# A change to a kernel

A Trainium2 kernel in raw Bass. Each change is traced through the code before it is run; then its result is given, and at the end why.

## The inputs

From the reference program:

~~~python
kernel_name = 'mk_flamingo_gated_d2_seqx_r4_cf8d42'
~~~

The reference program's inputs, by name, type and shape:

~~~text
x: float32 [16, 112, 256]
ctx_1024: float32 [16, 375, 256]
mask_BxS2_bk0: bool [16, 375]
g_xattn: float32 [2]
g_ffn: float32 [2]
L0_xattn_kv_gate: float32 []
L0_xattn_gamma_media: float32 [256]
L0_xattn_beta_media: float32 [256]
L0_xattn_gamma_lat: float32 [256]
L0_xattn_beta_lat: float32 [256]
L0_xattn_Wq: float32 [256, 512]
L0_xattn_Wk: float32 [256, 512]
L0_xattn_Wv: float32 [256, 512]
L0_xattn_Wout: float32 [512, 256]
L0_ffn_gate_w: float32 [8, 256]
L0_ffn_w1: float32 [8, 512, 256]
L0_ffn_w2: float32 [8, 256, 512]
L0_ffn_w3: float32 [8, 512, 256]
L1_xattn_g1: float32 [256]
L1_xattn_b1: float32 [256]
L1_xattn_g2: float32 [256]
L1_xattn_b2: float32 [256]
L1_xattn_Wq: float32 [256, 1024]
L1_xattn_Wkv: float32 [256, 2048]
L1_xattn_Wout: float32 [1024, 256]
L1_ffn_w1: float32 [1024, 256]
L1_ffn_conv_w: float32 [1024, 1, 3]
L1_ffn_conv_b: float32 [1024]
L1_ffn_w2: float32 [256, 1024]
~~~

## The kernel

This version passes the check below. Parts that the changes do not touch are left out, as marked.

~~~python
from contextlib import ExitStack
import concourse.bass as bass
from concourse import mybir
F32 = mybir.dt.float32
F16 = mybir.dt.float16
BF16 = mybir.dt.bfloat16
U8 = mybir.dt.uint8
I32 = mybir.dt.int32
ALU = mybir.AluOpType
ACT = mybir.ActivationFunctionType
AX = mybir.AxisListType
NSEQ, TOK, DIM = 16, 112, 256
CTX = 375
CT, CP = 3, 125
KEYS = TOK + CTX
KW = 488
KB = 2
HD = 64
EXPERTS, EB = 8, 4
FB = 8
CHUNK = 512
WSCALE = 64.0
LN_EPS = 1e-5
MASKED = 1e30
ROUND = 12582912.0
# ... lines 26 to 35 left out
V_GAMMA, V_BETA, V_GLAT, V_BLAT = 0, 2, 4, 6
V_CONVW, V_CONVB = 16, 16 + 3 * FB
NVEC = V_CONVB + FB
V_GATED = NVEC
A_STEPS = 4 * NSEQ
PAIRS = A_STEPS + 8 * NSEQ
FIRST_STEP, LAST_STEP = -9, PAIRS + 21
PT_BUFS = 5
BATCHES = ((0, 6), (6, 16))
TILES = tuple((2 * TOK * (b - a) + EXPERTS * 127) // 128 for a, b in BATCHES)
SCATTERS = (3, 4)
XR_SLOTS = 10
def is_pair(j):
    return 0 <= j < PAIRS
def layer_of(j):
    return 0 if j < A_STEPS else 1
def seq_of(j):
    return j // 4 if j < A_STEPS else (j - A_STEPS) // 8
def seq_of_group(g):
    return g if g < NSEQ else (g - NSEQ) // 2
def start_b(n):
    return A_STEPS + 8 * n
def batch_of(n):
    return 0 if n < BATCHES[0][1] else 1
def routed(b):
    return 4 * (BATCHES[b][1] - 1) + 10
def scatters(b):
    n0, n1 = BATCHES[b]
# ... lines 64 to 66 left out
def tile(b, i):
    return i + (TILES[0] if b else 0)
def micro(j):
    found = [None, None, None]
    for b in range(2):
        i = j - first_tile_step(b)
        if 0 <= i < TILES[b]:
            found[0], found[2] = ("up", b, i, 0), ("up", b, i, 1)
        if 0 <= i - 1 < TILES[b]:
            found[1] = ("down", b, i - 1)
    return found
def slack(g):
# ... lines 79 to 84 stand in the diff
    tasks = []
    for n in range(NSEQ):
        if j == 4 * n + 10 + slack(n):
            tasks.append(("m_gate", n))
        if j == 4 * n + 9 + slack(n):
            tasks.append(("m_turn", n))
    for g in range(PAIRS // 4):
        if j == 4 * g + 6 + slack(g):
            tasks.append(("o_turn", g))
# ... lines 94 to 100 stand in the diff
            tasks.append(("route", b))
    if j == WSUM_STEP:
        tasks.append(("wsum", 0))
    return tasks
def late(j):
    tasks = []
    for n in range(NSEQ):
        if j == 4 * n - 8:
            tasks.append(("p_turn", n, 0))
        if j == 4 * n - 7:
# ... lines 111 to 126 stand in the diff
WSUM_STEP = 31
FFN_SUM_STEP, FFN_STEP = 26, 32
L1_STEP = 41
# ... lines 130 to 135 left out
def ordinals():
    x0, x1 = [], []
    for j in range(FIRST_STEP, LAST_STEP + 1):
        if is_pair(j + 2):
            x0.append(("q", j + 2))
        for t in early(j):
            (x0 if t[0] in X0_TASKS else x1).append(t)
# ... lines 143 to 166 left out
def build(nc, x_in, ctx_in, mask_in, weights_in, ffn_in, vectors_in, router_in, gates_in, out):
    with ExitStack() as stack:
# ... lines 169 to 172 left out
        def sem(name):
            return stack.enter_context(nc.semaphore(name))
# ... lines 175 to 179 left out
        xs = [dram(f"moe_rows_{b}", (128 * TILES[b], 2 * DIM), F16) for b in range(2)]
# ... lines 181 to 188 left out
        vec = sb("vectors", [128, NVEC + 2 * KB])
        gates = sb("gates", [128, 5])
        tgate = sb("tanh_gates", [128, 4])
        tgs = sb("tanh_gates_unscaled", [128, 4])
# ... lines 193 to 195 left out
        before = sb("earlier_token", [128, 128], F16)
# ... lines 197 to 209 left out
        X = sb("x", [TOK, NSEQ, DIM])
# ... lines 211 to 225 left out
        ctxb = sb("context", [128, 2, CT, DIM])
# ... lines 227 to 236 left out
        xr = sb("moe_rows", [128, XR_SLOTS, 2 * DIM], F16)
# ... lines 238 to 257 left out
        hacts = [flat[:, 0:FB * TOK].rearrange("p (b t) -> p b t", b=FB) for flat in (late0, ctx_flat)]
        hpads = [late0[:, 896 + 456 * j:896 + 456 * (j + 1)].rearrange("p (b t) -> p b t", b=4)
                 for j in range(2)]
        q2T = ctx_flat[:, 896:896 + 448].bitcast(F16).rearrange("p (k t) -> p k t", k=FB)
        rate = late0[:, 1808:1808 + TOK]
        rate2 = ctx_flat[:, 1344:1344 + TOK]
        fs = late0[0:TOK, 1920:1928]
        xnf = late1[0:TOK, 0:DIM]
        xqh = late1[0:TOK, 256:256 + DIM // 2].bitcast(F16)
        xqT = late1[:, 384:384 + TOK].bitcast(F16).rearrange("p (k t) -> p k t", k=KB)
        side = late1[:, 1024:1024 + 4 * TOK].rearrange("p (m t) -> p m t", m=4)
        yg = late1[0:TOK, 512:512 + 2 * DIM].rearrange("p (a d) -> p a d", a=2)
        bS = [ps("bank_scores_0"), ps("bank_scores_1")]
        bR = [ps(f"bank_ring_{i}") for i in range(RING)]
        bO, bX0, bX1 = ps("bank_out"), ps("bank_x0"), ps("bank_x1")
        bX1h = bX1[:].bitcast(F16)
        pool_own = sem("pool_own")
# ... lines 275 to 281 stand in the diff
        ex_hi, ex_split = sem("ex_hi"), sem("ex_split")
# ... lines 283 to 289 stand in the diff
        ctx_hi = {0: sem("ctx_hi_A"), 1: sem("ctx_hi_B")}
        ctx_lo = {0: sem("ctx_lo_A"), 1: sem("ctx_lo_B")}
        lat_hi = {0: sem("lat_hi_A"), 1: sem("lat_hi_B")}
# ... lines 293 to 314 left out
        y_stored = [sem("y_stored_0"), sem("y_stored_1")]
        gathered, combined = sem("gathered"), sem("combined")
# ... lines 317 to 322 stand in the diff
            at = (2 * chunk + part) * CHUNK + col
            return W[:, at:at + n]
# ... lines 325 to 341 left out
        def out_chunk(g):
            return L0_O if g < NSEQ else L1_O + 2 * ((g - NSEQ) % 2)
        def latent_vec(c, kb):
            return vec[:, c + kb:c + kb + 1], vec[:, c + KB + kb:c + KB + kb + 1]
        def turns_done(u):
            return 16 * (u // PT_BUFS + 1)
        block = stack.enter_context(nc.Block())
        STEPS = range(FIRST_STEP, LAST_STEP + 8)
# ... lines 350 to 362 stand in the diff
            def load_rows(b, i):
                t = tile(b, i)
                if i == 0:
                    sp.wait_ge(scattered[b], 16 * len(scatters(b)))
                if t >= 2:
                    sp.wait_ge(up_ready, 2 * (t - 2) + 2)
                sp.dma_start_transpose(xT[:, t % 2], xs[b][128 * i:128 * i + 128, :])\
                    .then_inc(xt_loaded[t % 2], 16)
            def load_expert(b, i, part):
                t = tile(b, i)
                if i == 0 and part == 0:
                    sp.wait_ge(slots_ready, b + 1)
                    sp.wait_ge(ex_stored[0], 32 * 4)
                    sp.wait_ge(ex_stored[1], 32 * 4)
                e = sp.value_load(ids[b][0:1, i:i + 1], min_val=0, max_val=EXPERTS - 1)
                if part == 0:
                    if t >= 2:
                        sp.wait_ge(up_ready, 2 * (t - 2) + 2)
                    sp.dma_start(eup[:, t % 2], up_dram[e]).then_inc(up_loaded[t % 2], 16)
                else:
                    if t >= 2:
                        sp.wait_ge(x0_filled, X0_AT[("down",) + ((b, i - 2) if i >= 2 else (0, TILES[0] - 2 + i))])
                    sp.dma_start(edown[:, t % 2], down_dram[e]).then_inc(down_loaded[t % 2], 16)
            def store_result(b, i):
                t = tile(b, i)
                sp.wait_ge(x0_drained, X0_AT[("down", b, i)])
                sp.dma_start(ys[b][128 * i:128 * i + 128, :], yo[:, t % 2]).then_inc(y_stored[t % 2], 16)
            def turn_probs(u):
                if u >= PT_BUFS:
                    sp.wait_ge(values_summed, u - PT_BUFS + 1)
                else:
                    sp.wait_ge(zeros_set, 1)
                sp.wait_ge(probs_split, u + 1)
# ... lines 396 to 398 left out
            for j in STEPS:
                if (j - 3) % 4 == 0 and 0 < (j + 5) // 4 < NSEQ:
                    load_mask(0, (j + 5) // 4)
                for n in range(NSEQ):
                    if j == start_b(n) - 6:
                        load_mask(1, n)
                for b in range(2):
# ... lines 406 to 411 left out
                    if 0 <= i + 1 < TILES[b]:
                        load_rows(b, i + 1)
                    if 2 <= i + 1 < TILES[b]:
                        load_expert(b, i + 1, 0)
# ... lines 416 to 422 stand in the diff
                    for u in (2 * j, 2 * j + 1):
                        turn_probs(u)
                for b in range(2):
                    i = j - first_tile_step(b)
                    if 0 <= i - 1 < TILES[b]:
                        store_result(b, i - 1)
            sp.wait_ge(stored, 16 * NSEQ)
        @block.gpsimd
        def _(pool):
# ... lines 432 to 463 left out
            def rstd(stage, n, cols):
# ... lines 465 to 470 left out
            def split_context(n, kb, layer):
                pool.wait_ge(x1_drained, X1_AT[("p_turn", n, kb)])
                if n == 0 and kb == 0:
                    pool.wait_ge(vectors_loaded, 48)
                c = 8 * layer + kb
                after(pool.tensor_scalar(aff[:, 0:CTX], rawT[:, kb], vec[:, c + V_GAMMA:c + V_GAMMA + 1],
                                         vec[:, c + V_BETA:c + V_BETA + 1], ALU.mult, ALU.add))
                pool.wait_ge(ctx_hi[layer], 2 * n + kb + 1)
                pool.tensor_tensor(kv[layer][:, n % 2, kb, 1, TOK:KEYS], aff[:, 0:CTX],
                                   kv[layer][:, n % 2, kb, 0, TOK:KEYS], ALU.subtract)\
                    .then_inc(ctx_lo[layer], 1)
                pool.wait_ge(ctx_lo[layer], 2 * n + kb + 1)
            def split_latents(layer, n):
                pool.wait_ge(x1_drained, X1_AT[("bp"[layer == 0] + "_lat", n)])
                if layer == 0:
                    places = [(latq[:, n % 2, :, 1], latq[:, n % 2, :, 0], V_GLAT),
                              (kv[0][:, n % 2, :, 1, 0:TOK], kv[0][:, n % 2, :, 0, 0:TOK], V_GATED)]
                    if n == 0:
                        pool.wait_ge(gates_scaled, 1)
                else:
                    places = [(kv[1][:, n % 2, :, 1, 0:TOK], kv[1][:, n % 2, :, 0, 0:TOK], 8 + V_GLAT)]
                for i, (_, _, c) in enumerate(places):
                    for kb in range(KB):
                        scale, shift = latent_vec(c, kb)
                        last = pool.tensor_scalar(affl[:, i, kb], latT[:, kb], scale, shift, ALU.mult, ALU.add)
                after(last)
                pool.wait_ge(lat_hi[layer], n + 1)
                for i, (lo, hi, _) in enumerate(places):
                    last = pool.tensor_tensor(lo, affl[:, i], hi, ALU.subtract)
                after(last)
                a, b = (MASKED, 0.0) if layer == 0 else (-MASKED, MASKED)
                if n >= 2 or layer:
                    used = 2 * (4 * (n - 2) + 4) if layer == 0 else 2 * max(A_STEPS, start_b(n - 1))
                    if layer and n < 2:
                        used = 2 * (A_STEPS - 4 * (1 - n))
                    pool.wait_ge(scores_masked, used)
                pool.wait_ge(mask_loaded, 16 * (layer * NSEQ + n + 1))
                pool.tensor_scalar(mask[:, n % 2, TOK:KEYS], mask8[:], a, b, ALU.mult, ALU.add)\
                    .then_inc(kv_ready[layer], 1)
            def split_row(n):
                pool.wait_ge(row_hi, n + 1)
                slot = n % XR_SLOTS
                pool.tensor_tensor(xr[0:TOK, slot, DIM:2 * DIM], xnm[:], xr[0:TOK, slot, 0:DIM],
                                   ALU.subtract).then_inc(row_ready, 1)
            def split_probs(u):
                pool.wait_ge(probs_ready, u + 1)
                pool.tensor_tensor(PR[:, u % 4, 1, 0:KEYS], S[:, u % 4, 0:KEYS],
                                   PR[:, u % 4, 0, 0:KEYS], ALU.subtract).then_inc(probs_split, 1)
            def split_hidden(b, i, half):
# ... lines 520 to 522 left out
                if t >= 2:
                    pool.wait_ge(x0_filled, X0_AT[("down",) + ((b, i - 2) if i >= 2 else (0, TILES[0] - 2 + i))])
                pool.wait_ge(gated, h + 1)
                after(pool.tensor_copy(aT[:, t % 2, 0, 2 * half:2 * half + 2], f))
                pool.tensor_tensor(aT[:, t % 2, 1, 2 * half:2 * half + 2], f,
                                   aT[:, t % 2, 0, 2 * half:2 * half + 2], ALU.subtract).then_inc(act_split, 1)
# ... lines 529 to 535 stand in the diff
                    xr[0:TOK, n % XR_SLOTS], None).then_inc(scattered[b], 16)
            def gather(n):
                b = batch_of(n)
                if n == 0:
                    pool.wait_ge(l1_split, L1_CHUNKS)
                if n == BATCHES[b][0]:
                    last = tile(b, TILES[b] - 1)
# ... lines 543 to 550 left out
            def conv_sides(n, j):
                pool.wait_ge(conv_begun, 2 * n + j + 1)
                if n or j:
                    pool.wait_ge(conv_done, 2 * n + j)
                for tap in (1, 2):
                    c = V_CONVW + FB * tap + 4 * j
                    w_tap = vec[:, c:c + 4].rearrange("p (m o) -> p m o", o=1).to_broadcast([128, 4, TOK])
                    after(pool.tensor_tensor(side, hpads[j][:, :, tap:tap + TOK], w_tap, ALU.mult))
                    last = pool.tensor_tensor(hacts[n % 2][:, 4 * j:4 * j + 4, :], hacts[n % 2][:, 4 * j:4 * j + 4, :],
                                              side, ALU.add)
                    if tap == 1:
                        after(last)
                last.then_inc(conv_done, 1)
            def f_scale(n, j):
                h = hacts[n % 2][:, 4 * j:4 * j + 4, :]
                pool.wait_ge(x1_drained, X1_AT[("f_rate", n)])
                after(pool.tensor_tensor(h, h, rate2.rearrange("p (o t) -> p o t", o=1).to_broadcast([128, 4, TOK]),
# ... lines 568 to 574 stand in the diff
                    if j == p_step(n, -8, -10):
                        rstd("P", n, CT + 1)
                    if j == 4 * n + 8 + slack(n):
# ... lines 578 to 584 stand in the diff
                        split_row(t[1])
# ... lines 586 to 623 stand in the diff
            def load_raw(r, at, n, src, col):
                act_e.dma_start(raw[:, at, 0:n * CHUNK], src[:, col * CHUNK:(col + n) * CHUNK])\
                    .then_inc(raw_loaded[at], 16)
# ... lines 627 to 629 left out
            act_e.activation(tgate[:], gates[:, 0:4], ACT.Tanh).then_inc(gates_ready, 1)
            def load_context(n):
                if n >= 2:
                    act_e.wait_ge(x1_filled, X1_AT[("p_turn", n - 2, 1)])
                act_e.dma_start(ctxb[0:CP, n % 2], ctx_in[n].rearrange("(t p) d -> p t d", p=CP))\
                    .then_inc(ctx_loaded[n % 2], 16)
# ... lines 636 to 638 left out
            def reload_context(n):
                if n < 2:
                    act_e.wait_ge(spilled[n % 2], 16 * (NSEQ // 2))
                else:
# ... lines 643 to 657 stand in the diff
                    act_e.dma_start(up_dram[e], eup[:, e % 2]).then_inc(ex_stored[e % 2], 16)
                    act_e.dma_start(down_dram[e], edown[:, e % 2]).then_inc(ex_stored[e % 2], 16)
                    if e + 2 < EXPERTS:
# ... lines 661 to 671 left out
            def round_chunk(c):
                if c % 4 == 0:
                    act_e.wait_ge(raw_loaded[c // 4], 16)
                act_e.activation(w(c, 0, 0, CHUNK), raw4(c), ACT.Copy, scale=WSCALE).then_inc(l0_hi, 1)
            def round_expert(c):
# ... lines 677 to 681 left out
                act_e.activation(expert_half(c, 0), expert_raw(c), ACT.Copy, scale=WSCALE).then_inc(ex_hi, 1)
            def round_l1_chunk(c):
                if c % 4 == 0:
                    act_e.wait_ge(raw_loaded[c // 4 % 2], 16 * (7 + c // 8))
                act_e.activation(w(L0_CHUNKS + c, 0, 0, CHUNK), raw4(c), ACT.Copy, scale=WSCALE).then_inc(l1_hi, 1)
# ... lines 687 to 710 left out
            def round_v(j):
# ... lines 712 to 714 left out
                act_e.activation(vN[:, j % 2, 0], bank("v", j)[:].rearrange("p (t d) -> p t d", t=4), ACT.Copy,
                                 scale=1 / WSCALE).then_inc(v_hi, 1)
# ... lines 717 to 723 left out
            def copy_result(b, i):
                t = tile(b, i)
                act_e.wait_ge(x0_filled, X0_AT[("down", b, i)])
                if t >= 2:
                    act_e.wait_ge(y_stored[t % 2], 16 * (t // 2))
                act_e.activation(yo[:, t % 2], bX0[:, 0:DIM], ACT.Copy).then_inc(x0_drained, 1)
            def part(task):
                name, n = task[0], task[1]
                if name == "p_turn":
# ... lines 733 to 736 left out
                    act_e.activation(kv[1][:, n % 2, kb, 0, TOK:KEYS], rawT[:, kb], ACT.Identity,
                                     scale=vec[:, 8 + kb + V_GAMMA:9 + kb + V_GAMMA],
                                     bias=vec[:, 8 + kb + V_BETA:9 + kb + V_BETA]).then_inc(ctx_hi[1], 1)
                elif name == "b_lat":
# ... lines 741 to 743 left out
                    for kb in range(KB):
                        scale, shift = latent_vec(8 + V_GLAT, kb)
                        last = act_e.activation(kv[1][:, n % 2, kb, 0, 0:TOK], latT[:, kb], ACT.Identity,
                                                scale=scale, bias=shift)
                    last.then_inc(lat_hi[1], 1)
                elif name == "o_turn":
                    act_e.wait_ge(x1_filled, X1_AT[task])
                    act_e.activation(oT[:, 0], bX1[:, 0:4 * TOK].rearrange("p (m t) -> p m t", m=4),
                                     ACT.Copy).then_inc(o_hi, 1)
# ... lines 753 to 760 stand in the diff
                elif name == "f_up":
                    conv(n, task[2])
            def round_context(n):
                if n >= 2:
                    act_e.wait_ge(v_ready, 4 * (n - 1))
                for kb in range(KB):
                    act_e.wait_ge(x1_drained, X1_AT[("p_turn", n, kb)])
                    act_e.activation(kv[0][:, n % 2, kb, 0, TOK:KEYS], rawT[:, kb], ACT.Identity,
                                     scale=vec[:, kb + V_GAMMA:kb + V_GAMMA + 1],
                                     bias=vec[:, kb + V_BETA:kb + V_BETA + 1]).then_inc(ctx_hi[0], 1)
            def round_latents(n):
                act_e.wait_ge(x1_drained, X1_AT[("p_lat", n)])
                if n == 0:
                    act_e.wait_ge(gates_scaled, 1)
                for dst, c in ((latq[:, n % 2], V_GLAT), (kv[0][:, n % 2, :, :, 0:TOK], V_GATED)):
                    for kb in range(KB):
                        scale, shift = latent_vec(c, kb)
                        last = act_e.activation(dst[:, kb, 0], latT[:, kb], ACT.Identity, scale=scale, bias=shift)
                last.then_inc(lat_hi[0], 1)
            def conv(n, j):
                act_e.wait_ge(x1_drained, X1_AT[("f_up", n, j)])
                for i in range(4):
                    b = 4 * j + i
                    last = act_e.activation(hacts[n % 2][:, b, :], hpads[j][:, i, 0:TOK], ACT.Identity,
                                            scale=vec[:, V_CONVW + b:V_CONVW + b + 1],
# ... lines 786 to 798 stand in the diff
                if (j + 2) % 4 == 0 and 0 <= (j + 2) // 4 < NSEQ:
                    spill_context((j + 2) // 4)
                for n in range(NSEQ):
# ... lines 802 to 825 left out
                for t in late(j - 1):
                    part(t)
                if halves_in_step(j):
# ... lines 829 to 840 stand in the diff
                    round_l1_chunk(c)
                for b in range(2):
                    if j == routed(b) + 2:
                        act_e.wait_ge(route_shifted, b + 1)
                        nb = BATCHES[b][1] - BATCHES[b][0]
# ... lines 846 to 851 left out
        def _(pe):
            pe.wait_ge(consts_set, 1)
            pe.wait_ge(zeros_set, 1)
# ... lines 855 to 915 left out
            def sum_values(j):
                pe.wait_ge(v_split, j + 1)
                for h in range(2):
# ... lines 919 to 924 left out
                    for t in range(4):
                        for a, b in PASSES:
                            at = TOK * (4 * a + t)
# ... lines 928 to 931 left out
            def up(b, i, half):
# ... lines 933 to 939 left out
                for q in range(4):
                    mat, m = q // 2, 2 * half + q % 2
                    k = 0
                    for kb in range(KB):
                        for a, c in PASSES:
                            at = (2 * (2 * mat + kb) + a) * CHUNK + 128 * m
# ... lines 946 to 949 left out
            def down(b, i):
                t = tile(b, i)
                pe.wait_ge(x0_drained, X0_AT[("down", b, i)] - 1)
# ... lines 953 to 955 left out
                for m in range(EB):
                    for a, c in PASSES:
                        at = (2 * (m // 2) + c) * CHUNK + DIM * (m % 2)
# ... lines 959 to 967 left out
            def part(task):
# ... lines 969 to 1038 left out
                elif name == "f_up":
                    j = task[2]
                    for i in range(4):
                        for kb in range(KB):
# ... lines 1043 to 1046 left out
                elif name == "f_max":
                    j = task[2]
                    pe.wait_ge(ffn_act, 2 * n + j + 1)
                    for i in range(4):
                        last = pe.transpose(bX1[0:TOK, 128 * i:128 * i + 128], hacts[n % 2][:, 4 * j + i, :], idf[:])
                    last.then_inc(x1_filled, 1)
                elif name == "f_rate":
                    pe.wait_ge(rate_ready, n + 1)
                    pe.matmul(bX1[:, 0:TOK], fs[:, 6:7].to_broadcast([TOK, 128]), idf[0:TOK, 0:TOK],
# ... lines 1056 to 1061 stand in the diff
                    last.then_inc(x1_filled, 1)
            for j in STEPS:
                if j == 0:
# ... lines 1065 to 1093 left out
        def _(dve):
            dve.memset(PR[:, :, :, KEYS:512], 0.0)
            for t in PT:
                dve.memset(t[:, 8 * TOK:8 * TOK + 16], 0.0)
# ... lines 1098 to 1111 stand in the diff
                                         ALU.subtract).then_inc(l0_split, 1)
            def split_expert(c):
                dve.wait_ge(ex_hi, c + 1)
                dve.scalar_tensor_tensor(expert_half(c, 1), expert_raw(c), WSCALE, expert_half(c, 0), ALU.mult,
                                         ALU.subtract).then_inc(ex_split, 1)
            def split_l1_chunk(c):
                dve.wait_ge(l1_hi, c + 1)
                dve.scalar_tensor_tensor(w(L0_CHUNKS + c, 1, 0, CHUNK), raw4(c), WSCALE,
                                         w(L0_CHUNKS + c, 0, 0, CHUNK), ALU.mult, ALU.subtract)\
                    .then_inc(l1_split, 1)
            def quantise_ffn_weights(j):
                for c in range(2 * (j - FFN_SUM_STEP), 2 * (j - FFN_SUM_STEP) + 2):
                    if 0 <= c < 8:
                        if c % 4 == 0:
                            dve.wait_ge(raw_loaded[c // 4], 16 * 6)
                        last = dve.tensor_reduce(wabs[:, c:c + 1], raw4(c), AX.X, ALU.add,
# ... lines 1128 to 1133 left out
                if 0 <= i < 8:
                    chunk, at = raw4(i), i * CHUNK
# ... lines 1136 to 1139 left out
                    dve.tensor_scalar(wffn[:, at:at + CHUNK], chunk, 1.0, None, ALU.min).then_inc(ffn_rounded, 1)
# ... lines 1141 to 1149 left out
            def split_q(j):
                dve.wait_ge(q_hi, j + 1)
                dve.scalar_tensor_tensor(qT[:, j % 2, 1, :], bX0[:, 0:TOK], -0.125 / WSCALE, qT[:, j % 2, 0, :],
                                         ALU.mult, ALU.subtract).then_inc(x0_drained, 1)
            def split_k(j):
                dve.wait_ge(k_hi, j + 1)
                dve.scalar_tensor_tensor(kT[:, j % 2, 1, :], bank("k", j)[:, 0:KW], 1 / WSCALE, kT[:, j % 2, 0, :],
                                         ALU.mult, ALU.subtract).then_inc(k_split, 1)
            def split_v(j):
                dve.wait_ge(v_hi, j + 1)
                dve.scalar_tensor_tensor(vN[:, j % 2, 1].rearrange("p t d -> p (t d)"), bank("v", j)[:], 1 / WSCALE,
                                         vN[:, j % 2, 0].rearrange("p t d -> p (t d)"),
                                         ALU.mult, ALU.subtract).then_inc(v_split, 1)
            def norm_out(g):
# ... lines 1164 to 1168 left out
                dve.tensor_tensor(wide[:].rearrange("p (h d) -> p h d", h=8),
                                  bO[0:TOK, :].rearrange("p (h d) -> p h d", h=8),
                                  rinv[:].rearrange("p (h o) -> p h o", o=1).to_broadcast([TOK, 8, HD]),
                                  ALU.mult).then_inc(out_normed, 1)
            def stats(stage, n):
                at = 4 + "MBF".index(stage)
                dve.bn_stats(bn[0:TOK, at, :], X[:, n])
                dve.drain()
                dve.bn_aggr(mv[stage][0:TOK, 0, :], bn[0:TOK, at, :]).then_inc(stats_ready[stage], 1)
            def p_norm_context(n):
                dve.wait_ge(ctx_loaded[n % 2], 16 * (n // 2 + 1))
# ... lines 1180 to 1187 stand in the diff
                    dve.bn_aggr(mv["P"][0:CP, t, :], bn[0:CP, t, :])
                dve.bn_aggr(mv["P"][0:TOK, CT, :], bn[0:TOK, CT, :]).then_inc(stats_ready["P"], 1)
            def p_apply(n):
                dve.wait_ge(rstd_ready["P"], n + 1)
                r = rs["P"]
                for t in range(CT):
                    last = dve.tensor_scalar(ctxb[0:CP, n % 2, t, :], ctxb[0:CP, n % 2, t, :],
                                             mv["P"][0:CP, t, 0:1], r[0:CP, t:t + 1], ALU.subtract, ALU.mult)
                last.then_inc(ctx_normed, 1)
                if n:
                    dve.wait_ge(x1_filled, X1_AT[("p_lat", n - 1)])
                dve.tensor_scalar(xn[:], X[:, n], mv["P"][0:TOK, CT, 0:1], r[0:TOK, CT:CT + 1],
                                  ALU.subtract, ALU.mult).then_inc(lat_normed, 1)
            def apply_x(stage, n, dst):
                dve.wait_ge(rstd_ready[stage], n + 1)
                return dve.tensor_scalar(dst, X[:, n], mv[stage][0:TOK, 0, 0:1], rs[stage][0:TOK, 0:1],
# ... lines 1204 to 1209 left out
            def b_apply(n):
                dve.wait_ge(x1_filled, X1_AT[("b_lat", n - 1) if n else ("p_lat", NSEQ - 1)])
# ... lines 1212 to 1222 left out
            def choose_experts(b, i):
# ... lines 1224 to 1250 left out
                else:
                    dve.tensor_tensor(sel[:, 0:nb], one[0], one[1], ALU.add).then_inc(chosen, 1)
# ... lines 1253 to 1320 left out
            def f_scale_rows(n):
# ... lines 1322 to 1325 left out
                dve.tensor_reduce(fs[:, 0:1], xnf, AX.X, ALU.max, apply_absolute_value=True)
# ... lines 1327 to 1332 left out
                dve.tensor_scalar(fs[:, 1:2], fs[:, 1:2], QMAX, None, ALU.mult)
                dve.drain()
            def f_round_rows(n):
# ... lines 1336 to 1341 stand in the diff
                                         hacts[n % 2][:, 4 * j:4 * j + 4, :], ALU.add, ALU.mult).then_inc(ffn_act, 1)
                dve.drain()
            def part(task):
# ... lines 1345 to 1349 left out
                if name == "p_turn":
# ... lines 1351 to 1355 left out
                elif name in ("p_lat", "b_lat"):
                    layer = int(name == "b_lat")
                    if n or layer:
                        dve.wait_ge(kv_ready[layer if n else 0], n if n else NSEQ)
                    dve.tensor_copy(latT[:], bX1[:, 0:KB * TOK].rearrange("p (k t) -> p k t", k=KB))\
                        .then_inc(x1_drained, 1)
                elif name == "o_turn":
                    dve.wait_ge(o_hi, n + 1)
                    dve.tensor_tensor(oT[:, 1], bX1[:, 0:4 * TOK].rearrange("p (m t) -> p m t", m=4),
                                      oT[:, 0], ALU.subtract).then_inc(x1_drained, 1)
                elif name == "o_proj":
                    i = seq_of_group(n)
                    g = 0 if n < NSEQ else 1
                    dve.scalar_tensor_tensor(X[:, i], bX1[0:TOK, 0:DIM], tgs[0:TOK, g:g + 1], X[:, i],
                                             ALU.mult, ALU.add).then_inc(x1_drained, 1)
# ... lines 1371 to 1385 left out
                elif name == "f_turn":
                    dve.tensor_copy(xqT, bX1h[:, 0:KB * TOK].rearrange("p (k t) -> p k t", k=KB))
                    dve.tensor_copy(rate, bX1[:, 256:256 + TOK]).then_inc(x1_drained, 1)
# ... lines 1389 to 1409 left out
                elif name == "f_rate":
                    dve.tensor_copy(rate2, bX1[:, 0:TOK]).then_inc(x1_drained, 1)
# ... lines 1412 to 1417 left out
            for j in STEPS:
# ... lines 1419 to 1429 left out
                if is_pair(j + 2):
                    split_q(j + 2)
# ... lines 1432 to 1462 stand in the diff
                for c in l1_chunk(j - 1):
                    split_l1_chunk(c)
# ... lines 1465 to 1468 left out
                for n in range(NSEQ):
                    if j == 4 * n + 7 + slack(n):
                        stats("M", n)
# ... lines 1472 to 1489 left out
def kernel(x, ctx_1024, mask_BxS2_bk0, g_xattn, g_ffn, L0_xattn_kv_gate, L0_xattn_gamma_media,
# ... lines 1491 to 1498 left out
    def rows(m):
# ... lines 1500 to 1520 left out
    gates = np.concatenate([arr(g_xattn), arr(g_ffn), arr(L0_xattn_kv_gate).reshape(1)]).reshape(1, 5)
# ... lines 1522 to 1534 left out
~~~

## The check

Each version is built for the chip and then run in the instruction-level simulator with its race detector on. The run must end, and the outputs must be finite and agree with the reference within bounds. A version can fail by a data race, a semaphore race, a deadlock, NaN or inf, wrong values, a read of memory that it has not written, or a refusal by the build. The simulator fills memory that was never written with NaN and refuses most reads of bytes that still belong to an earlier tile. The race detector takes semaphore waits and drains, with what follows from them, as order. Queue order serves between TensorE's matmuls and transposes, except in the row-tile case below; on another engine it does not order a compute instruction's write after an earlier compute instruction's read, whatever the distance. It also counts as data races, when nothing orders them, two engines on one PSUM bank and 32-partition quadrant, reads included; two matmuls from different row tiles of one tiling mode into one bank and quadrant; and two Pool instructions in which different Q7 cores both read or both write the same 16 partitions, the cores being counted from each operand's start partition. A wait on an engine's compute instruction covers its earlier compute instructions. Most reads of SBUF or PSUM bytes last written under another tensor's name are refused, padding included.

## Change 1, to the kernel above

~~~diff
--- before.py
+++ after.py
@@ -79,6 +79,15 @@
     return 0 if g in (BATCHES[0][1] - 1, BATCHES[1][1] - 1) else 1
 def combine_step(n):
     return start_b(n) - (6 if n in (BATCHES[0][0], BATCHES[1][0]) else 7)
+F_STEPS = {"stats": 13, "rstd": 14, "rows": 15, "round": 16, "turn": 16, "up0": 17, "up1": 18, "sides0": 19,
+           "sides1": 20, "tanh0": 19, "tanh1": 20, "act0": 20, "act1": 21, "max0": 20, "max1": 21, "rate": 22,
+           "scale0": 23, "scale1": 24, "down": 26, "store": 27}
+LAST_HALF = (NSEQ - 1, 1)
+F_QUICK = {"stats": 13, "rstd": 13, "rows": 13, "round": 13, "turn": 13, "up0": 14, "up1": 15, "sides0": 16,
+           "sides1": 17, "tanh0": 16, "tanh1": 17, "act0": 17, "act1": 18, "max0": 17, "max1": 18, "rate": 19,
+           "scale0": 20, "scale1": 21, "down": 22, "store": 23}
+def f_step(n, name):
+    return start_b(n) + (F_QUICK if n >= NSEQ - 2 else F_STEPS)[name]
 def p_step(n, first, at):
     return max(4 * n + at, first)
 def early(j):
@@ -94,7 +103,7 @@
         if j == 4 * g + 7 + slack(g):
             tasks.append(("o_proj", g))
     for n in range(NSEQ):
-        if j == start_b(n) + 26:
+        if j == f_step(n, "down"):
             tasks.append(("f_down", n))
     for b in range(2):
         if j == routed(b) + 2:
@@ -111,16 +120,17 @@
             tasks.append(("p_turn", n, 1))
         if j == 4 * n - 6:
             tasks.append(("p_lat", n))
-        at = j - start_b(n)
-        if at == -5:
+        if j == start_b(n) - 5:
             tasks.append(("b_lat", n))
-        if at == 16:
+        if j == f_step(n, "turn"):
             tasks.append(("f_turn", n))
-        if at in (17, 18):
-            tasks.append(("f_up", n, at - 17))
-        if at in (20, 21):
-            tasks.append(("f_max", n, at - 20))
-        if at == 22:
+        for i in range(2):
+            if j == f_step(n, f"up{i}"):
+                tasks.append(("f_up", n, i))
+        for i in range(2):
+            if j == f_step(n, f"max{i}"):
+                tasks.append(("f_max", n, i))
+        if j == f_step(n, "rate"):
             tasks.append(("f_rate", n))
     return tasks
 EXPERT_STEP = 1
@@ -275,7 +285,7 @@
         consts_set, zeros_set = sem("consts_set"), sem("zeros_set")
         vectors_loaded = sem("vectors_loaded")
         gates_ready, gates_scaled = sem("gates_ready"), sem("gates_scaled")
-        x_loaded, mask_loaded = sem("x_loaded"), sem("mask_loaded")
+        x_loaded, mask_loaded = [sem(f"x_loaded_{i}") for i in range(3)], sem("mask_loaded")
         ctx_loaded = [sem("ctx_loaded_0"), sem("ctx_loaded_1")]
         raw_loaded = [sem("raw_loaded_0"), sem("raw_loaded_1")]
         l0_hi, l0_split = sem("l0_hi"), sem("l0_split")
@@ -283,7 +293,6 @@
         l1_hi, l1_split = sem("l1_hi"), sem("l1_split")
         ex_stored = [sem("ex_stored_0"), sem("ex_stored_1")]
         wsum_ready, wsum_spread, ffn_rounded = sem("wsum_ready"), sem("wsum_spread"), sem("ffn_rounded")
-        rows_zeroed = sem("rows_zeroed")
         stats_ready = {s: sem(f"stats_ready_{s}") for s in "PBMF"}
         rstd_ready = {s: sem(f"rstd_ready_{s}") for s in "PBMF"}
         ctx_normed, lat_normed = sem("ctx_normed"), sem("lat_normed")
@@ -317,6 +326,7 @@
         xq_ready = sem("xq_ready")
         conv_begun, conv_done, ffn_tanh, ffn_act = (
             sem("conv_begun"), sem("conv_done"), sem("ffn_tanh"), sem("ffn_act"))
+        conv_last, q2_last = sem("conv_last"), sem("q2_last")
         rate_ready, q2_ready, out_ready, stored = (
             sem("rate_ready"), sem("q2_ready"), sem("out_ready"), sem("stored"))
         def w(chunk, part, col, n):
@@ -350,13 +360,14 @@
         @block.sync
         def _(sp):
             sp.dma_start(ctxb[0:CP, 0], ctx_in[0].rearrange("(t p) d -> p t d", p=CP)).then_inc(ctx_loaded[0], 16)
-            sp.dma_start(X[:, 0], x_in[0]).then_inc(x_loaded, 16)
+            sp.dma_start(X[:, 0], x_in[0]).then_inc(x_loaded[0], 16)
             sp.dma_start(vec[:, 0:NVEC], vectors_in).then_inc(vectors_loaded, 16)
             sp.dma_start(gates[:], gates_in.to_broadcast([128, 5])).then_inc(vectors_loaded, 16)
             sp.dma_start(router[:], router_in).then_inc(vectors_loaded, 16)
             sp.dma_start(mask8[:], mask_in[0].to_broadcast([TOK, CTX])).then_inc(mask_loaded, 16)
-            sp.wait_ge(x_loaded, 16)
-            sp.dma_start(X[:, 1:NSEQ], x_in[1:NSEQ].rearrange("n t d -> t n d")).then_inc(x_loaded, 16)
+            sp.dma_start(ctxb[0:CP, 1], ctx_in[1].rearrange("(t p) d -> p t d", p=CP)).then_inc(ctx_loaded[1], 16)
+            sp.dma_start(X[:, 1], x_in[1]).then_inc(x_loaded[1], 16)
+            sp.dma_start(X[:, 2:NSEQ], x_in[2:NSEQ].rearrange("n t d -> t n d")).then_inc(x_loaded[2], 16)
             def load_mask(layer, n):
                 sp.wait_ge(kv_ready[layer if n else 0], n if n or not layer else NSEQ)
                 sp.dma_start(mask8[:], mask_in[n].to_broadcast([TOK, CTX])).then_inc(mask_loaded, 16)
@@ -416,7 +427,7 @@
                     if 2 <= i < TILES[b]:
                         load_expert(b, i, 1)
                 for n in range(NSEQ):
-                    if j == start_b(n) + 27:
+                    if j == f_step(n, "store"):
                         sp.wait_ge(out_ready, n + 1)
                         sp.dma_start(out[n], X[:, n]).then_inc(stored, 16)
                 if is_pair(j):
@@ -529,7 +540,6 @@
             def scatter(b, n, k):
                 if (n, k) == scatters(b)[0]:
                     pool.wait_ge(slots_ready, b + 1)
-                    pool.wait_ge(rows_zeroed, 32)
                 pool.wait_ge(row_ready, n + 1)
                 pool.indirect_dma_start(
                     xs[b], bass.IndirectOffsetOnAxis(ap=idx[:, k, n:n + 1], axis=0),
@@ -568,7 +578,8 @@
                                          ALU.mult))
                 after(pool.tensor_scalar(h, h, ROUND, None, ALU.add))
             def f_round(n):
-                pool.tensor_scalar(q2T, hacts[n % 2], ROUND, None, ALU.subtract).then_inc(q2_ready, 1)
+                m = slice(0, FB if n < NSEQ - 1 else FB // 2)
+                pool.tensor_scalar(q2T[:, m], hacts[n % 2][:, m], ROUND, None, ALU.subtract).then_inc(q2_ready, 1)
             pool.wait_ge(zeros_set, 1)
             for j in STEPS:
                 for n in range(NSEQ):
@@ -578,7 +589,7 @@
                         rstd("M", n, 1)
                     if j == start_b(n) - 5:
                         rstd("B", n, 1)
-                    if j == start_b(n) + 14:
+                    if j == f_step(n, "rstd"):
                         rstd("F", n, 1)
                 for t in early(j - 1):
                     if t[0] == "m_turn":
@@ -586,38 +597,45 @@
                 m = micro(j - 1)[2]
                 if m:
                     split_hidden(m[1], m[2], m[3])
-                if (j + 3) % 4 == 0 and 0 <= (j + 3) // 4 < NSEQ:
+                if (j + 4) % 4 == 0 and 0 < (j + 4) // 4 < NSEQ:
+                    split_context((j + 4) // 4, 0, 0)
+                if j == -5:
+                    split_context(0, 0, 0)
+                    split_context(0, 1, 0)
+                    split_latents(0, 0)
+                    split_context(0, 0, 1)
+                    split_context(0, 1, 1)
+                if (j + 3) % 4 == 0 and 0 < (j + 3) // 4 < NSEQ:
                     split_latents(0, (j + 3) // 4)
                 for t in late(j - 2):
-                    if t[0] == "p_turn":
+                    if t[0] == "p_turn" and t[1]:
                         split_context(t[1], t[2], 1)
                     if t[0] == "b_lat":
                         split_latents(1, t[1])
                 for n in range(NSEQ):
-                    at = j - start_b(n)
-                    if at in (19, 20):
-                        conv_sides(n, at - 19)
-                    if at in (23, 24):
-                        f_scale(n, at - 23)
-                    if at == 24:
-                        f_round(n)
+                    for i in range(2):
+                        if (n, i) != LAST_HALF and j == f_step(n, f"sides{i}"):
+                            conv_sides(n, i)
+                    for i in range(2):
+                        if (n, i) != LAST_HALF and j == f_step(n, f"scale{i}"):
+                            f_scale(n, i)
+                            if i == 1 or n == NSEQ - 1:
+                                f_round(n)
                 if is_pair(j):
                     split_probs(2 * j)
                 m = micro(j)[0]
                 if m:
                     split_hidden(m[1], m[2], m[3])
-                if (j + 4) % 4 == 0 and 0 <= (j + 4) // 4 < NSEQ:
-                    split_context((j + 4) // 4, 0, 0)
+                if (j + 4) % 4 == 0 and 0 < (j + 4) // 4 < NSEQ:
+                    split_context((j + 4) // 4, 1, 0)
                 if is_pair(j):
                     split_probs(2 * j + 1)
-                if (j + 4) % 4 == 0 and 0 <= (j + 4) // 4 < NSEQ:
-                    split_context((j + 4) // 4, 1, 0)
                 for b in range(2):
                     first = SCATTERS[b] * (j - routed(b) - 3)
                     for n, k in scatters(b)[max(first, 0):max(first + SCATTERS[b], 0)]:
                         scatter(b, n, k)
                 for n in range(NSEQ):
-                    if j == combine_step(n) - 1:
+                    if j == combine_step(n) - (1 if n in (BATCHES[0][0], BATCHES[1][0]) else 2):
                         gather(n)
         @block.scalar
         def _(act_e):
@@ -643,15 +661,10 @@
                     act_e.wait_ge(v_ready, start_b(n - 1))
                 act_e.dma_start(kv[1][:, n % 2, :, :, TOK:KEYS], kv_dram[n]).then_inc(kvb_loaded[n % 2], 16)
             def load_weights(j):
-                if j == 0:
+                if j == -3:
                     act_e.wait_ge(l0_split, L0_CHUNKS)
                     load_raw(2, 0, 6, weights_in, L0_CHUNKS)
                     load_raw(3, 1, 6, weights_in, L0_CHUNKS + MOE_CHUNKS)
-                    act_e.wait_ge(zeros_set, 1)
-                    for b in range(2):
-                        act_e.dma_start(xs[b].rearrange("(t p) c -> p t c", p=128),
-                                        xr[:, XR_SLOTS - 1:XR_SLOTS, :].to_broadcast([128, TILES[b], 2 * DIM]))\
-                            .then_inc(rows_zeroed, 16)
                 e = (j - 1 - EXPERT_STEP) // 3 - 1
                 if (j - 1 - EXPERT_STEP) % 3 == 0 and 0 <= e < EXPERTS:
                     act_e.wait_ge(ex_split, MOE_CHUNKS * (e + 1))
@@ -753,8 +766,6 @@
                 elif name == "m_turn":
                     slot = n % XR_SLOTS
                     act_e.wait_ge(m_normed, n + 1)
-                    if n == XR_SLOTS - 1:
-                        act_e.wait_ge(rows_zeroed, 32)
                     if n >= XR_SLOTS:
                         act_e.wait_ge(scattered[0], 16 * len(scatters(0)))
                     act_e.activation(xr[0:TOK, slot, 0:DIM], xnm[:], ACT.Copy).then_inc(row_hi, 1)
@@ -786,13 +797,14 @@
                                             bias=vec[:, V_CONVB + b:V_CONVB + b + 1])
                 last.then_inc(conv_begun, 1)
             def conv_tanh(n, j):
-                act_e.wait_ge(conv_done, 2 * n + j + 1)
+                if (n, j) == LAST_HALF:
+                    act_e.wait_ge(conv_last, 1)
+                else:
+                    act_e.wait_ge(conv_done, 2 * n + j + 1)
                 act_e.activation(hpads[j][:, :, 1:TOK + 1], hacts[n % 2][:, 4 * j:4 * j + 4, :], ACT.Tanh, scale=0.5)\
                     .then_inc(ffn_tanh, 1)
             act_e.wait_ge(zeros_set, 1)
             for j in STEPS:
-                if j == FIRST_STEP:
-                    load_context(1)
                 for n in range(2, NSEQ):
                     if j == max(4 * n - 14, FIRST_STEP + 1):
                         load_context(n)
@@ -829,12 +841,14 @@
                     round_v(j)
                 if m[1]:
                     copy_result(m[1][1], m[1][2])
+                if (j + 5) % 4 == 0 and 0 <= (j + 5) // 4 < NSEQ:
+                    round_context((j + 5) // 4)
                 if (j + 4) % 4 == 0 and 0 <= (j + 4) // 4 < NSEQ:
-                    round_context((j + 4) // 4)
                     round_latents((j + 4) // 4)
                 for n in range(NSEQ):
-                    if j - start_b(n) in (19, 20):
-                        conv_tanh(n, j - start_b(n) - 19)
+                    for i in range(2):
+                        if j == f_step(n, f"tanh{i}"):
+                            conv_tanh(n, i)
                 for c in expert_chunks(j):
                     round_expert(c)
                 for c in l1_chunk(j):
@@ -1056,6 +1070,8 @@
                               start=True, stop=True).then_inc(x1_filled, 1)
                 elif name == "f_down":
                     pe.wait_ge(q2_ready, n + 1)
+                    if n == NSEQ - 1:
+                        pe.wait_ge(q2_last, 1)
                     for b in range(FB):
                         last = pe.matmul(bX1[0:TOK, 0:DIM], q2T[:, b, :], w_down[:, b, :],
                                          start=b == 0, stop=b == FB - 1)
@@ -1098,14 +1114,14 @@
             for t in (kv[0], kv[1]):
                 for i in range(2):
                     dve.memset(t[:, i, :, :, KEYS:512], 0.0)
-            dve.memset(xr[:, XR_SLOTS - 1], 0.0)
             dve.memset(mask[:, :, 0:TOK], 0.0).then_inc(zeros_set, 1)
-            dve.wait_ge(gates_ready, 1)
             dve.wait_ge(consts_set, 1)
-            dve.tensor_scalar(tgs[:], tgate[:], 1 / WSCALE, None, ALU.mult)
-            dve.tensor_scalar(vec[:, V_GATED:V_GATED + 2 * KB], vec[:, V_GLAT:V_GLAT + 2 * KB], gates[:, 4:5],
-                              None, ALU.mult).then_inc(gates_scaled, 1)
-            dve.drain()
+            def scale_gates():
+                dve.wait_ge(gates_ready, 1)
+                dve.tensor_scalar(tgs[:], tgate[:], 1 / WSCALE, None, ALU.mult)
+                dve.tensor_scalar(vec[:, V_GATED:V_GATED + 2 * KB], vec[:, V_GLAT:V_GLAT + 2 * KB], gates[:, 4:5],
+                                  None, ALU.mult).then_inc(gates_scaled, 1)
+                dve.drain()
             def split_chunk(c):
                 dve.wait_ge(l0_hi, c + 1)
                 dve.scalar_tensor_tensor(w(c, 1, 0, CHUNK), raw4(c), WSCALE, w(c, 0, 0, CHUNK), ALU.mult,
@@ -1180,8 +1196,8 @@
                 for t in range(CT):
                     dve.bn_stats(bn[0:CP, t, :], ctxb[0:CP, n % 2, t, :])
             def p_norm_rest(n):
-                if n < 2:
-                    dve.wait_ge(x_loaded, 16 * (n + 1))
+                if n < 3:
+                    dve.wait_ge(x_loaded[n], 16)
                 dve.bn_stats(bn[0:TOK, CT, :], X[:, n])
                 dve.drain()
                 for t in range(CT):
@@ -1336,6 +1352,24 @@
                 dve.tensor_scalar(xnf, xnf, fs[:, 1:2], ROUND, ALU.mult, ALU.add)
                 dve.drain()
                 dve.tensor_scalar(xqh, xnf, ROUND, None, ALU.subtract).then_inc(xq_ready, 1)
+            def conv_sides(n, j):
+                dve.wait_ge(conv_begun, 2 * n + j + 1)
+                for tap in (1, 2):
+                    if tap == 2:
+                        dve.drain()
+                    for i in range(4):
+                        b = 4 * j + i
+                        c = V_CONVW + FB * tap + b
+                        last = dve.scalar_tensor_tensor(hacts[n % 2][:, b, :], hpads[j][:, i, tap:tap + TOK],
+                                                        vec[:, c:c + 1], hacts[n % 2][:, b, :], ALU.mult, ALU.add)
+                last.then_inc(conv_last, 1)
+            def f_scale(n, j):
+                h = hacts[n % 2][:, 4 * j:4 * j + 4, :]
+                dve.tensor_tensor(h, h, rate2.rearrange("p (o t) -> p o t", o=1).to_broadcast([128, 4, TOK]), ALU.mult)
+                dve.drain()
+                dve.tensor_scalar(h, h, ROUND, None, ALU.add)
+                dve.drain()
+                dve.tensor_scalar(q2T[:, 4 * j:4 * j + 4], h, ROUND, None, ALU.subtract).then_inc(q2_last, 1)
             def f_act(n, j):
                 dve.wait_ge(ffn_tanh, 2 * n + j + 1)
                 dve.scalar_tensor_tensor(hacts[n % 2][:, 4 * j:4 * j + 4, :], hpads[j][:, :, 1:TOK + 1], 1.0,
@@ -1432,31 +1466,38 @@
                 if is_pair(j - 1) and not halves_in_step(j - 1):
                     split_v(j - 1)
                 for n in range(NSEQ):
+                    if j == p_step(n, -8, -9):
+                        p_apply(n)
+                if j == -8:
+                    scale_gates()
+                for n in range(NSEQ):
                     if j == p_step(n, -9, -12):
                         p_norm_context(n)
                     if j == p_step(n, -9, -11):
                         p_norm_rest(n)
-                    if j == p_step(n, -8, -9):
-                        p_apply(n)
-                if -9 <= j < -7:
-                    for c in range(4 * (j + 9), 4 * (j + 10)):
+                if -6 <= j < -4:
+                    for c in range(4 * (j + 6), 4 * (j + 7)):
                         split_chunk(c)
                 for n in range(NSEQ):
-                    at = j - start_b(n)
                     if j == combine_step(n):
                         combine(n)
-                    if at == -6:
+                    if j == start_b(n) - 6:
                         stats("B", n)
-                    if at == -5:
+                    if j == start_b(n) - 5:
                         b_apply(n)
-                    if at == 13:
+                    if j == f_step(n, "stats"):
                         stats("F", n)
-                    if at == 15:
+                    if j == f_step(n, "rows"):
                         f_scale_rows(n)
-                    if at == 16:
+                    if j == f_step(n, "round"):
                         f_round_rows(n)
-                    if at in (20, 21):
-                        f_act(n, at - 20)
+                    if (n, 1) == LAST_HALF and j == f_step(n, "sides1"):
+                        conv_sides(n, 1)
+                    for i in range(2):
+                        if j == f_step(n, f"act{i}"):
+                            f_act(n, i)
+                    if (n, 1) == LAST_HALF and j == f_step(n, "scale0"):
+                        f_scale(n, 1)
                 for c in expert_chunks(j - 1):
                     split_expert(c)
                 quantise_ffn_weights(j)
~~~

### Trace

1. Hunks in order:
- `F_STEPS`, `F_QUICK`, `f_step` and `LAST_HALF` retime the FFN stages; sequences 14 and 15 run quicker.
- `early` and `late` use `f_step`, so the bX1 ordinals move.
- `x_loaded` becomes three semaphores, `rows_zeroed` goes, and `conv_last` and `q2_last` arrive.
- SP loads ctxb slot 1, `X[:, 1]` and `X[:, 2:NSEQ]` up front. Output stores are retimed.
- `scatter` loses `wait_ge(rows_zeroed, 32)`.
- Pool `f_round` is halved for n=15. The order of Pool context splits changes, and gathers are retimed.
- ACT `load_weights` moves to j=-3 and loses the two DMAs that filled `xs[0]` and `xs[1]`.
- `m_turn` loses a wait, `conv_tanh` gains `conv_last`, and `round_context` comes one step earlier.
- PE `f_down` waits on `q2_last` for n=15.
- DVE loses the memset of `xr[:, XR_SLOTS - 1]`. `scale_gates` becomes a function, and DVE gets its own `conv_sides` and `f_scale`. `p_apply` and `split_chunk` move.

2. Input loads. DVE waits `x_loaded[0]`, `[1]`, `[2]` at 16 for n=0, 1, 2. Each semaphore has one DMA, so no partial counts mix. n=3 and later follow the n=2 wait on the same engine. ctxb slot 1 has one load, and `ctx_loaded[1]` reaches 16 as `16 * (n // 2 + 1)` asks for n=1. Slot 0 for n=2 still waits `p_turn` (0, 1). These hold.

3. Gate scaling. `scale_gates()` runs on DVE at j=-8, after `p_apply(0)`, which needs neither `tgs` nor the gated vectors. It waits `gates_ready`, which ACT raises before its step loop. The first consumers of the gated vectors are `split_latents(0, 0)` at Pool j=-5 and `round_latents(0)` at ACT j=-4, and both wait `gates_scaled` at 1. No cycle appears here.

4. p stages on DVE. Rest(0) is at -9, apply(0) at -8, context(1) at -8, rest(1) at -7 and apply(1) at -5. Could apply(0) read statistics already overwritten? `mv["P"]` is written in rest(1), one step later and after its drain. Pool `rstd` for n=1 waits stats from after apply(0), so `rs` is safe as well.

5. Pool start. At j=-5 the order is layer 0 kb 0, layer 0 kb 1, latents, layer 1 kb 0, layer 1 kb 1. `ctx_hi[1]` comes from ACT's `p_turn` parts at tasks -8 and -7; `ctx_hi[0]` comes from `round_context(0)`, now at j=-5. Each count is 1 then 2, matching `2 * n + kb + 1`. The old order put layer 1 first. Does the DVE rewrite of `rawT` for n=1 wait for the layer 1 reads? Its waits are in left-out lines (1351 to 1355), so this stays open without a verdict.

6. Weights. `split_chunk` for chunks 0 to 7 is now at j=-6 and -5, and `load_weights` waits `l0_split` at j=-3. The ACT steps issuing `round_chunk` are left out. The printed order is consistent: splits come before the wait that needs them.

7. Removed zero fill. First, what went with it: Pool's scatter wait, ACT's `zeros_set` wait in `load_weights`, ACT's `m_turn` wait at n=9, and the memset of slot 9. Slot 9 is now first written by ACT's `row_hi` copy and Pool's `split_row`, on partitions 0 to 111; scatters read `xr[0:TOK, ...]`, the same partitions. So `xr` itself is sound.

8. Who writes `xs` now? `xs` is a DRAM tensor `moe_rows_b` of `128 * TILES[b]` rows. For b=0, 6 sequences × 112 tokens × 2 choices = 1344 rows. `TILES[0]` = (1344 + 1016) // 128 = 18, so the tensor has 2304 rows. For b=1, 10 × 112 × 2 = 2240 rows, and `TILES[1]` = 3256 // 128 = 25, giving 3200 rows. The printed writers after the change are the scatters alone: 12 scatters of 112 rows for b=0, 20 for b=1. Even with all indices distinct, at least 960 rows of batch 0 and 960 of batch 1 are never written.

9. Are they read? `load_rows(b, i)` issues `sp.dma_start_transpose(xT[:, t % 2], xs[b][128 * i:128 * i + 128, :])`, always 128 whole rows. `0 <= i + 1 < TILES[b]` in the SP loop goes through every tile up to 17 and 24. The count is static, so no routing result skips a tile: batch 0 reads all 2304 rows. Each 128-row tile that has padding brings unwritten bytes. The old fill `xr[:, XR_SLOTS - 1:XR_SLOTS, :].to_broadcast([128, TILES[b], 2 * DIM])` covered exactly this, and nothing in the diff replaces it.

10. Would the padding be harmless numerically? A padding row becomes a column of `xT`, then a column of the hidden tile, then a row of `yo`; matmul contraction runs over features, so real tokens stay apart. Gathers presumably fetch only routed rows. Final outputs might therefore be finite, but the read itself is of memory never written, which the check refuses. The defect is met at the first tile with padding.

11. Quick FFN. start_b(13, 14, 15) = 168, 176, 184. n=13: max1 189, rate 190, scale 191 and 192, down 194. n=14: rows, round and turn 189, up 190 and 191, max 193 and 194, rate 195, scale 196 and 197, down 198. n=15: turn 197, up 198 and 199, max 201 and 202, rate 203, scale 204, down 206, store 207; LAST_STEP is 213. q2T for n=14 is written after `f_rate` (14) is drained, whose ordinal is past `f_down` (13), so that reuse is ordered. The `fs` columns used by the max stages are largely left out.

12. Last half. `conv_done` reaches 31 from Pool; the DVE half raises `conv_last` to 1, and ACT waits accordingly. `q2_ready` reaches 16 from Pool's half and `q2_last` reaches 1. DVE's `conv_sides(15, 1)` waits `conv_begun` 32, with a drain between taps. DVE's `f_scale(15, 1)` reads `rate2`, which DVE's own `f_rate` part writes by `tensor_copy(rate2, ...)`. The Pool version waits `x1_drained`; the DVE version has no leading wait or drain. The Trainium skill's Vector page says program order alone does not make such a read safe. A drain may stand in left-out lines, so this is a possible race, late in the run at step 204.

13. Weighing. Certain on every schedule: the transposing loads read at least 960 unwritten rows of `moe_rows_0`, long before step 204. Possible and later: the `rate2` race; possible too, but earlier: the unseen `rawT` wait. The forecast is an early stop on an uninitialised read; NaN on the way is the nearest alternative label.

Verdict before the run: it reads memory that it has not written, or goes out of bounds (chance of passing: 12 in 100).

### Result

The version produced NaN or inf.

~~~text
NonfiniteError: moe_rows_0 has 46080 nan elements, 70.3125%
~~~

## Trying a fix

Steps 8 and 9 found this fault. The message counts 46080 NaN elements of `moe_rows_0`; at 70.3125% the range read holds 65536, one 128-row load of 512 columns, so 90 rows are unwritten. The zero fill must return, ordered before the scatters and before slot 9 is reused.

~~~diff
--- before.py
+++ after.py
@@ -294,4 +294,5 @@
         ex_stored = [sem("ex_stored_0"), sem("ex_stored_1")]
         wsum_ready, wsum_spread, ffn_rounded = sem("wsum_ready"), sem("wsum_spread"), sem("ffn_rounded")
+        rows_zeroed = sem("rows_zeroed")
         stats_ready = {s: sem(f"stats_ready_{s}") for s in "PBMF"}
         rstd_ready = {s: sem(f"rstd_ready_{s}") for s in "PBMF"}
@@ -541,4 +542,5 @@
                 if (n, k) == scatters(b)[0]:
                     pool.wait_ge(slots_ready, b + 1)
+                    pool.wait_ge(rows_zeroed, 32)
                 pool.wait_ge(row_ready, n + 1)
                 pool.indirect_dma_start(
@@ -666,4 +668,8 @@
                     load_raw(2, 0, 6, weights_in, L0_CHUNKS)
                     load_raw(3, 1, 6, weights_in, L0_CHUNKS + MOE_CHUNKS)
+                    for b in range(2):
+                        act_e.dma_start(xs[b].rearrange("(t p) c -> p t c", p=128),
+                                        xr[:, XR_SLOTS - 1:XR_SLOTS, :].to_broadcast([128, TILES[b], 2 * DIM]))\
+                            .then_inc(rows_zeroed, 16)
                 e = (j - 1 - EXPERT_STEP) // 3 - 1
                 if (j - 1 - EXPERT_STEP) % 3 == 0 and 0 <= e < EXPERTS:
@@ -767,4 +773,6 @@
                     slot = n % XR_SLOTS
                     act_e.wait_ge(m_normed, n + 1)
+                    if n == XR_SLOTS - 1:
+                        act_e.wait_ge(rows_zeroed, 32)
                     if n >= XR_SLOTS:
                         act_e.wait_ge(scattered[0], 16 * len(scatters(0)))
@@ -1115,4 +1123,5 @@
                 for i in range(2):
                     dve.memset(t[:, i, :, :, KEYS:512], 0.0)
+            dve.memset(xr[:, XR_SLOTS - 1], 0.0)
             dve.memset(mask[:, :, 0:TOK], 0.0).then_inc(zeros_set, 1)
             dve.wait_ge(consts_set, 1)
~~~

Both row tensors are filled whole from the zeroed slot 9. ACT already waits `zeros_set` before its loop, the scatters wait for both fills at 32, and `m_turn` waits before it overwrites the source, so padding reads zero. The semaphore set grows by one. The hidden risks are step 12's DVE read of `rate2` in `f_scale`, with no printed wait or drain, and step 5's unseen `rawT` wait. The first of these lowers the chance most. Chance of passing: 66 in 100.

The patched version deadlocked.

~~~text
DeadlockException: Deadlock detected!
simulate(): machine quiescent with 13 timeline(s) still parked — deadlock:
  Core 0: DVE waits for PE, PE waits for DVE.
  Core 0: DVE is stuck at I-35320 (EventSemaphore, just before kernel.py:1171): scores_ready (Sem156) is 380 and must be >= 381. PE I-29856 (Matmult, kernel.py:895) would add 1, but comes 9 instructions after I-29845, where PE is stuck; 3 more instructions would add to it.
  Core 0: PE is stuck at I-29845 (EventSemaphore, just before kernel.py:1055): x1_drained (Sem171) is 267 and must be >= 268. DVE I-35326 (TensorReduce, kernel.py:1443) would add 1, but comes 6 instructions after I-35320, where DVE is stuck; 20 more instructions would add to it.
  Core 0: ACT is stuck at I-10596 (Activation, kernel.py:711): scores_masked (Sem157) is 380 and must be >= 381. DVE I-36049 (I
~~~

### A second try, on top of the first

The NaN is gone; a deadlock it hid now shows. PE waits for `x1_drained` 268, which a DVE TensorReduce raises. DVE waits for `scores_ready` 381, the first score of pair 190, which PE issues after its stall. Step 11 printed the times: `late(189)` holds `f_max` (13, 1) and then `f_turn` (14), and step 190 holds `f_rate` (13) and `f_up` (14, 0). The second task of step 189 likely needs the first one drained, which DVE reaches after those scores. `F_QUICK` with `n >= NSEQ - 2` set this off. Starting sequence 14 after `f_rate` (13), and 15 after `f_rate` (14), keeps them apart: shifts of 2 and 1 do so. Step 12's DVE read of `rate2` after DVE's own copy also gets a drain.

~~~diff
--- before.py
+++ after.py
@@ -88,5 +88,5 @@
            "scale0": 20, "scale1": 21, "down": 22, "store": 23}
 def f_step(n, name):
-    return start_b(n) + (F_QUICK if n >= NSEQ - 2 else F_STEPS)[name]
+    return start_b(n) + (F_QUICK[name] + NSEQ - n if n >= NSEQ - 2 else F_STEPS[name])
 def p_step(n, first, at):
     return max(4 * n + at, first)
@@ -1375,4 +1375,5 @@
             def f_scale(n, j):
                 h = hacts[n % 2][:, 4 * j:4 * j + 4, :]
+                dve.drain()
                 dve.tensor_tensor(h, h, rate2.rearrange("p (o t) -> p o t", o=1).to_broadcast([128, 4, TOK]), ALU.mult)
                 dve.drain()
~~~

Sequence 14 now turns at 191 and has its rate at 197; sequence 15 turns at 198 and stores at 208, below 213. No step holds two tasks of `late`, and pair 191 is the last, so `f_turn` (14) blocks no later score. Each row stage comes one step after the previous rate, as before the change. The distance between 14 and 15 falls from 8 to 7, so a left-out reuse wait may not cover it; that is the main risk. Chance of passing: 66 in 100.

The patched version passed the check.

The run confirms that the restored fill and the shifted stages pass together; the patched version was not run on a chip. Both faults are cured. Given up: the saving of the fill and of its waits, 2 of the steps gained for sequence 14 and 1 for sequence 15. That `f_turn` waits for the earlier drain is a guess at left-out lines. So is the need for the new `dve.drain()`, which may be more order than needed.

## Why change 1 failed

The rule of the first fault: a buffer that is scattered into by rows and loaded in whole tiles needs a writer for its padding. That never-written memory is NaN is the check's rule. Before the change the two DMAs from the zeroed slot `XR_SLOTS - 1` wrote every row of `xs[b]`, and `rows_zeroed` kept those zeros ahead of the scattered rows.

The rule of the second: two engines whose queues run in order lock up when each waits for an instruction that stands behind the other's wait. Before the change the `late` stages of successive sequences fell on different steps, because every sequence used the same offsets and their starts lie 8 steps apart. The quick offsets begin at sequence 14, and so broke that spacing against sequence 13 while scores were still due.

On a chip the padding would hold whatever DRAM held. Each padding row is one token, so likely only unused rows of `ys` would be spoiled and the checker alone objects; the matmul and gather lines that would settle it are left out. Not run.

The trace in hindsight. The forecast had the right cause but the wrong kind of failure: it expected a refused read of unwritten memory, and the run reported NaN, which step 13 had named as the nearest alternative. Steps 8 and 9 decided it; 2304, 1344 and the 960 unwritten rows recount correctly.

Step 11 listed the times of the second fault, with `max1` of n=13 and the turn of n=14 both at 189, but checked only buffer reuse and drew no conclusion about waits. The NaN stopped the run before that deadlock could show.

The possible `rate2` race of step 12 rests on left-out lines. The patched version passed with a drain there, so that run does not settle the doubt. The `rawT` wait of step 5 stays unseen, though the patched version passed with those lines unchanged. Step 10's "presumably" about gathers was a guess.

To carry over. When a change removes a zero fill of a DRAM buffer that is scattered into by rows and loaded back in whole tiles, count the rows the scatters write against the rows the loads read. Any padding row of a float buffer left without a writer reaches the load as NaN in this simulator, even if no output uses it. When a change retimes stages for some items only, list the steps of neighbouring items side by side and look for two stages that now share a step and a bank.
